# Attention phase: row-max score matmuls rotate over three PSUM banks shared with the max transpose, and are interleaved with the value matmuls

A Trainium2 kernel in raw Bass, reviewed for correctness before it was run.

## The reference

~~~python
import numpy as np
import jax
import jax.numpy as jnp
def _softmax(x, axis=-1):
    return jax.nn.softmax(x, axis=axis)
def _gelu(x):
    return jax.nn.gelu(x, approximate=True)
def _silu(x):
    return jax.nn.silu(x)
def _sigmoid(x):
    return jax.nn.sigmoid(x)
def _layernorm(x, axis=-1, eps=1e-05):
    m = jnp.mean(x, axis=axis, keepdims=True)
    v = jnp.var(x, axis=axis, keepdims=True)
    return (x - m) / jnp.sqrt(v + eps)
def _scatter_add(tgt, idx, src, axis=0):
    return tgt.at[idx].add(src)
def _segment_sum(src, seg, n):
    return jax.ops.segment_sum(src, seg, n)
kernel_name = 'mk_decoder_preln_d1_seqx_r2_f0b5b6'
def setup_inputs(seed: int=0):
    np.random.seed(seed)
    _w = jnp.asarray
    def _rec_inputs():
        import jax
        import jax.numpy as jnp
        _rk = jax.random.key(seed)
        x = 7.22e-05 + 1 * jax.random.normal(jax.random.fold_in(_rk, 1), (2, 2048, 512), jnp.float32)
        _lenS = 2048 - jax.random.randint(jax.random.fold_in(_rk, 7), (2,), 0, max(1, 2048 // 4) + 1, jnp.int32)
        _lenS2 = 77 - jax.random.randint(jax.random.fold_in(_rk, 8), (2,), 0, max(1, 77 // 4) + 1, jnp.int32)
        _ctx_1024P = jax.random.normal(jax.random.fold_in(_rk, 11), (2, 16, 512), jnp.float32)
        _ctx_1024c = jax.random.dirichlet(jax.random.fold_in(_rk, 511), 0.3 * jnp.ones((16,), jnp.float32), (2, 77))
        _ctx_1024t = jnp.einsum('bsk,bkd->bsd', _ctx_1024c, _ctx_1024P)
        _ctx_1024t = _ctx_1024t * jax.lax.rsqrt(jnp.mean(jnp.square(_ctx_1024t)) + 1e-12) * 0.953939
        ctx_1024 = -4.77421e-07 + 0.031248 * (_ctx_1024t + 0.3 * jax.random.normal(jax.random.fold_in(_rk, 611), (2, 77, 512), jnp.float32))
        return (x, ctx_1024)
    x, ctx_1024 = _rec_inputs()
    def _L0_attn_setup():
        import jax, jax.numpy as jnp
        import numpy as np
        B, S, D, H = (4, 1024, 512, 16)
        DK = D // H
        def apply_rope(x, pos, inv_freq):
            sincos = pos[:, :, None].astype(jnp.float32) * inv_freq
            sin = jnp.repeat(jnp.sin(sincos), 2, axis=-1)[:, None]
            cos = jnp.repeat(jnp.cos(sincos), 2, axis=-1)[:, None]
            x_rot = jnp.stack([-x[..., 1::2], x[..., ::2]], axis=-1).reshape(x.shape)
            return x * cos + x_rot * sin
        key = jax.random.key(seed)
        ks = jax.random.split(key, 5)
        scale = 1.0 / np.sqrt(D)
        x = jax.random.normal(ks[0], (B, S, D), dtype=jnp.float32)
        W_q = jax.random.normal(ks[1], (D, D), dtype=jnp.float32) * scale
        W_k = jax.random.normal(ks[2], (D, D), dtype=jnp.float32) * scale
        W_v = jax.random.normal(ks[3], (D, D), dtype=jnp.float32) * scale
        W_o = jax.random.normal(ks[4], (D, D), dtype=jnp.float32) * scale
        return {'x': x, 'W_q': W_q, 'W_k': W_k, 'W_v': W_v, 'W_o': W_o}
    _L0_attn_all = _L0_attn_setup()
    _L0_attn_in = {k: v for k, v in _L0_attn_all.items() if k in ('W_q', 'W_k', 'W_v', 'W_o')}
    del _L0_attn_all
    def _L0_xattn_setup():
        import jax, jax.numpy as jnp
        import numpy as np
        E, T, H, F = (8, 512, 512, 2048)
        key = jax.random.key(seed)
        k1, k2, k3 = jax.random.split(key, 3)
        x = jax.random.normal(k1, (E, T, H), dtype=jnp.float32)
        w1 = jax.random.normal(k2, (E, F, H), dtype=jnp.float32) * (1.0 / np.sqrt(H))
        w2 = jax.random.normal(k3, (E, F, H), dtype=jnp.float32) * (1.0 / np.sqrt(F))
        return {'x': x, 'w1': w1, 'w2': w2}
    _L0_xattn_all = _L0_xattn_setup()
    _L0_xattn_in = {k: v for k, v in _L0_xattn_all.items() if k in ()}
    del _L0_xattn_all
    def _L0_ffn_setup():
        import jax, jax.numpy as jnp
        import numpy as np
        MAX_VAL = 100.0
        key = jax.random.key(seed)
        k1, k2, k3 = jax.random.split(key, 3)
        B, S, D_IN, D_OUT = (4, 4096, 512, 512)
        x = jax.random.normal(k1, (B, S, D_IN), dtype=jnp.float32)
        weights = jax.random.normal(k2, (D_OUT, D_IN), dtype=jnp.float32)
        scale = jnp.ones((D_OUT,), dtype=jnp.float32)
        bias = jax.random.normal(k3, (D_OUT,), dtype=jnp.float32)
        return {'x': x, 'weights': weights, 'scale': scale, 'bias': bias}
    _L0_ffn_all = _L0_ffn_setup()
    _L0_ffn_in = {k: v for k, v in _L0_ffn_all.items() if k in ('weights', 'scale', 'bias')}
    del _L0_ffn_all
    return {'x': x, 'ctx_1024': ctx_1024, 'L0_attn_W_q': _L0_attn_in['W_q'], 'L0_attn_W_k': _L0_attn_in['W_k'], 'L0_attn_W_v': _L0_attn_in['W_v'], 'L0_attn_W_o': _L0_attn_in['W_o'], 'L0_ffn_weights': _L0_ffn_in['weights'], 'L0_ffn_scale': _L0_ffn_in['scale'], 'L0_ffn_bias': _L0_ffn_in['bias']}
def reference(x, ctx_1024, L0_attn_W_q, L0_attn_W_k, L0_attn_W_v, L0_attn_W_o, L0_ffn_weights, L0_ffn_scale, L0_ffn_bias):
    import jax
    import jax.numpy as jnp
    def _L0_attn_ref(x, W_q, W_k, W_v, W_o):
        import jax, jax.numpy as jnp
        import numpy as np
        B, S, D, H = (4, 1024, 512, 16)
        DK = D // H
        def apply_rope(x, pos, inv_freq):
            sincos = pos[:, :, None].astype(jnp.float32) * inv_freq
            sin = jnp.repeat(jnp.sin(sincos), 2, axis=-1)[:, None]
            cos = jnp.repeat(jnp.cos(sincos), 2, axis=-1)[:, None]
            x_rot = jnp.stack([-x[..., 1::2], x[..., ::2]], axis=-1).reshape(x.shape)
            return x * cos + x_rot * sin
        b, s, _ = x.shape
        pos = jnp.arange(s)[None, :]
        inv_freq = 1.0 / 10000.0 ** (jnp.arange(0, DK, 2, dtype=jnp.float32) / DK)
        def proj(W):
            return (x @ W.T).reshape(b, s, H, DK).transpose(0, 2, 1, 3)
        Q = apply_rope(proj(W_q), pos, inv_freq)
        K = apply_rope(proj(W_k), pos, inv_freq)
        V = proj(W_v)
        scores = jnp.einsum('bhqd,bhkd->bhqk', Q, K) / jnp.sqrt(jnp.float32(DK))
        attn = jax.nn.softmax(scores, axis=-1)
        out = jnp.einsum('bhqk,bhkd->bhqd', attn, V)
        out = out.transpose(0, 2, 1, 3).reshape(b, s, D)
        return out @ W_o.T
    def _L0_xattn_ref(x, w1, w2):
        import jax, jax.numpy as jnp
        import numpy as np
        E, T, H, F = (8, 512, 512, 2048)
        h = jnp.einsum('eth,efh->etf', x, w1)
        g = jax.nn.gelu(h, approximate=True)
        out = jnp.einsum('etf,efh->eth', g, w2)
        return out
    def _L0_ffn_ref(x, weights, scale, bias):
        import jax, jax.numpy as jnp
        import numpy as np
        MAX_VAL = 100.0
        w = (weights >= 0.0).astype(x.dtype) * 2.0 - 1.0
        y = jnp.einsum('bsi,oi->bso', x, w)
        y = y * scale + bias
        y = jnp.clip(y, -MAX_VAL, MAX_VAL)
        return y
    x = x + _L0_attn_ref(_layernorm(x, axis=-1), L0_attn_W_q, L0_attn_W_k, L0_attn_W_v, L0_attn_W_o)
    x = x + _L0_xattn_ref(_layernorm(x, axis=-1), ctx_1024, ctx_1024)
    x = x + _L0_ffn_ref(_layernorm(x, axis=-1), L0_ffn_weights, L0_ffn_scale, L0_ffn_bias)
    return x
_drawn_inputs = setup_inputs
def setup_inputs(seed=0):
    import zlib
    import numpy as np
    out = dict(_drawn_inputs(seed))
    spreads = {'L0_ffn_scale': (1.0, 0.2)}
    factors = {}
    for name, (base, spread) in spreads.items():
        noise = np.random.default_rng([zlib.crc32(name.encode()), seed]).standard_normal(out[name].shape)
        drawn = base * np.exp(spread * noise) if base else spread * noise
        out[name] = jnp.asarray(drawn.astype(out[name].dtype))
    for name, factor in factors.items():
        out[name] = (out[name] * factor).astype(out[name].dtype)
    return out
~~~

## The kernel before

This version passed the check below.

Parts that the change does not touch are left out, as marked.

~~~python
from contextlib import ExitStack
import numpy as np
import concourse.bass as bass
from concourse import mybir
F32 = mybir.dt.float32
F16 = mybir.dt.float16
ALU = mybir.AluOpType
ACT = mybir.ActivationFunctionType
AX_X = mybir.AxisListType.X
P = 128
B, S, D = 2, 2048, 512
H = 16
DK = D // H
T = 77
NTOK = B * S
CH = D // P
BLK = 512
TB = BLK // P
NBLK = NTOK // BLK
WS = 64.0
EPS = 1e-5
CLIP = 100.0
SM_SCALE = 1.0 / float(np.sqrt(np.float32(DK)))
KT = S // P
UQ = 1024
NU = B * H * S // UQ
NSTEP = NU * KT
SR = 3 * DK
MR = SR
AHEAD = 22
NP = 8
POOL_TILES = (0, 1, 3, 4, 6, 7, 9, 10, 12, 13)
TBLK = 256
# ... lines 34 to 41 left out
def decoder_layer(nc, x, ctx_in, wq, wk, wv, wo, wf, fscale, fbias, ident_in, cos_in, sin_in, out):
    r_scr = nc.dram_tensor("r_scr", (2, UQ), F32, kind="Internal").ap()
    q_scr = nc.dram_tensor("q_scr", (B, 2, D, S), F16, kind="Internal").ap()
    k_scr = nc.dram_tensor("k_scr", (B, 2, D, S), F16, kind="Internal").ap()
    att_scr = nc.dram_tensor("att_scr", (B, D, S), F32, kind="Internal").ap()
# ... lines 47 to 49 left out
    with ExitStack() as top:
        def sb(name, shape, dt, st=top):
            return st.enter_context(nc.sbuf_tensor(name, shape, dt))
        def sem(name, st=top):
            return st.enter_context(nc.semaphore(name))
        ps = top.enter_context(nc.psum_tensor("ps", [P, 8, 512], F32))
        ident = sb("ident", [P, P], F32)
        v_all = sb("v_all", [P, B * H, KT, DK], F32)
        with ExitStack() as st:
# ... lines 59 to 63 left out
            x_in = [sem(f"x_in{i}", st) for i in range(2)]
            weights(nc, sb, sem, ps, wT, ident, cos, sin, xin, tab_in, x_in, wq, wk, wv, x_t, ident_in, cos_in, sin_in)
            project(nc, sb, sem, ps, wT, ident, v_all, cos, sin, xin, tab_in, x_in, x_t, q_scr, k_scr)
        wT = {"wo": sb("woT", [P, 2, CH, D], F16)}
        wfT = sb("wfT", [P, CH, D], F16)
# ... lines 69 to 71 left out
        fbi = sb("fbi", [P, D], F32)
        late = late_weights(sb, sem, ps, wT, wfT, ctxT, ctxr, ident, fsc, fbi, ctx_in, wo, wf, fscale, fbias, top)
        attend(nc, sb, sem, ps, ident, v_all, q_scr, k_scr, r_scr, att_scr, late)
        tail(nc, sb, sem, ps, wT, wfT, ctxT, ctxr, ident, fsc, fbi, x_s, att_scr, out_s)
def weights(nc, sb, sem, ps, wT, ident, cos, sin, xin, tab_in, x_in, wq, wk, wv, x_t, ident_in, cos_in, sin_in):
    with ExitStack() as st:
# ... lines 78 to 83 left out
        NB = 8
# ... lines 85 to 91 left out
        def in_order(m, a, pattern):
            return a.rearrange(pattern, e=2) if m < 2 else a
        with nc.Block() as block:
            @block.sync
            def _(sp):
                sp.dma_start(ident[:, :], ident_in).then_inc(id_in, 16)
                for i, w in enumerate((wq, wk, wv)):
                    sp.dma_start(wraw[:, i, :, :], w.rearrange("(o p) i -> p o i", p=P)).then_inc(w_in[i], 16)
# ... lines 100 to 104 left out
            def _(pe):
                pe.wait_ge(id_in, 16)
                for j, (m, c) in enumerate(jobs):
# ... lines 108 to 112 left out
                    for o in range(CH):
                        ins = pe.transpose(ps[:, j % NB, o * P:(o + 1) * P], wraw[:, m, o, c * P:(c + 1) * P], ident[:, :])
                    ins.then_inc(turned, 1)
            @block.scalar
# ... lines 117 to 121 left out
            def _(dve):
                for j in range(len(jobs)):
                    dve.wait_ge(hi_done, j + 1)
                    dve.scalar_tensor_tensor(dst(j, 1), src(j), WS, dst(j, 0), ALU.mult, ALU.subtract).then_inc(lo_done, 1)
class late_weights:
    def __init__(self, sb, sem, ps, wT, wfT, ctxT, ctxr, ident, fsc, fbi, ctx_in, wo, wf, fscale, fbias, st):
        self.ps, self.wT, self.wfT, self.ctxT, self.ctxr, self.ident = ps, wT, wfT, ctxT, ctxr, ident
        self.fsc, self.fbi = fsc, fbi
        self.ctx_in, self.w_dram, self.fscale, self.fbias = ctx_in, (wo, wf), fscale, fbias
# ... lines 131 to 151 left out
    def src(self, j):
        bank = self.ps[:, self.bank(j), :]
        return bank.rearrange("p (c t) -> p c t", c=CH)[:, :, 0:T] if self.jobs[j][0] == "ctx" else bank
    def load(self, sp):
        for i, w in enumerate(self.w_dram):
# ... lines 157 to 160 left out
    def turn(self, pe):
        ps, ident = self.ps, self.ident
        for j, (m, c) in enumerate(self.jobs):
            if j == 0:
# ... lines 165 to 172 left out
            for o in range(CH):
                if m == "ctx":
                    ins = pe.transpose(ps[:, self.bank(j), o * P:o * P + T], self.craw[:, c, o * P:(o + 1) * P], ident[0:T, 0:T])
                else:
                    ins = pe.transpose(ps[:, self.bank(j), o * P:(o + 1) * P], self.wraw[:, 0 if m == "wo" else 1, o, c * P:(c + 1) * P],
                                       ident[:, :])
            ins.then_inc(self.turned, 1)
    def high(self, act):
        for j, (m, _) in enumerate(self.jobs):
            act.wait_ge(self.turned, j + 1)
            act.activation(self.dst(j, 0), self.src(j), ACT.Copy, scale=1.0 if m == "wf" else WS).then_inc(self.hi_done, 1)
    def early(self, act, dve):
        if act is not None:
            act.wait_ge(self.c_in, 16)
            for b in range(B):
                act.activation(self.ctxr[:, b, 0, :], self.craw[:, b, :], ACT.Copy, scale=WS).then_inc(self.c_hi, 1)
        if dve is not None:
            dve.wait_ge(self.w_in[1], 16)
            dve.tensor_scalar(self.wraw[:, 1, :, :], self.wraw[:, 1, :, :], 0.0, 0.5, ALU.is_ge, ALU.subtract).then_inc(self.signed, 1)
            for b in range(B):
                dve.wait_ge(self.c_hi, b + 1)
                dve.scalar_tensor_tensor(self.ctxr[:, b, 1, :], self.craw[:, b, :], WS, self.ctxr[:, b, 0, :], ALU.mult, ALU.subtract)
            dve.wait_ge(self.sc_in, 32)
            dve.tensor_scalar(self.fsc[:, :], self.fsc[:, :], 2.0, None, ALU.mult)
    def low(self, dve):
        for j, (m, _) in enumerate(self.jobs):
            if m != "wf":
                dve.wait_ge(self.hi_done, j + 1)
                dve.scalar_tensor_tensor(self.dst(j, 1), self.src(j), WS, self.dst(j, 0), ALU.mult, ALU.subtract).then_inc(self.lo_done, 1)
def project(nc, sb, sem, ps, wT, ident, v_all, cos, sin, xin, tab_in, x_in, x_t, q_scr, k_scr):
    NT = 2 * CH
    with ExitStack() as st:
# ... lines 205 to 213 left out
        EC, OS, OC, ES = range(4)
# ... lines 215 to 244 left out
        with nc.Block() as block:
# ... lines 246 to 270 left out
            def _(dve):
# ... lines 272 to 275 left out
                def variance(i, b):
# ... lines 277 to 280 left out
                    dve.wait_ge(aggr, TB * (n + 1))
                    dve.tensor_scalar(var[:, :], mv[:, :, 1], EPS, None, ALU.add).then_inc(var_ok, 1)
                def inverse(i, b):
                    n = 2 * i + b
                    dve.wait_ge(std_ok, n + 1)
                    dve.reciprocal(rstd[:, :], std[:, :]).then_inc(rstd_ok, 1)
                def normalise(i, b, t):
# ... lines 288 to 290 left out
                    dve.tensor_scalar(xh[:, t, :], xin[:, b, t, :], mv[:, t, 0:1], rstd[:, t:t + 1],
                                      ALU.subtract, ALU.mult).then_inc(normed, 1)
                norm_steps = [[lambda i, b, t=t: statistics(i, b, t)] for t in range(TB)] + [[variance], [], [inverse]] \
                    + [[lambda i, b, t=t: normalise(i, b, t)] for t in range(TB)]
# ... lines 295 to 303 left out
                def rope(i, b, following):
                    n = 2 * i + b
                    for o in range(NT + 3):
                        if o % 2 == 0 and o < NT:
                            g, q = NT * n + o, NT // 2 * n + o // 2
                            dve.wait_ge(raw_ok, g + 1)
                            after(dve, phi, g - 3)
                            after(dve, plo, g - 3)
                            dve.tensor_tensor(prod[:, o // 2 % 2, EC, :], raw[:, o % 4, :], cos[:, bass.ds(i * BLK, BLK)],
                                              ALU.mult).then_inc(ec_ok, 1)
                        if 2 <= o < NT + 2:
                            r = o - 2
# ... lines 316 to 320 left out
                            dve.tensor_tensor(prod[:, r // 2 % 2, into, :], prod[:, r // 2 % 2, into, :], prod[:, r // 2 % 2, other, :],
                                              ALU.add if e else ALU.subtract).then_inc(ro_ok, 1)
                        if o >= 3:
                            r = o - 3
# ... lines 325 to 335 left out
                def two(i, last):
                    low(i, 0)
                    rope(i - 1, 1, (i, 1))
                    low(i, 1)
                    rope(i, 0, None if last else (i + 1, 0))
                with dve.Fori(1, NBLK // 2 - 1) as i:
                    two(i, False)
                two(NBLK // 2 - 1, True)
                rope(NBLK // 2 - 1, 1, None)
            @block.tensor
            def _(pe):
                def turn(i, b):
                    n = 2 * i + b
                    pe.wait_ge(normed, TB * (n + 1))
                    for c in range(CH):
# ... lines 351 to 353 left out
                        for t in range(TB):
                            ins = pe.transpose(ps[:, c % 2, t * P:(t + 1) * P], xh[:, t, c * P:(c + 1) * P], ident[:, :])
                        ins.then_inc(turned, 1)
                def three(dst, lhs, rhs):
# ... lines 358 to 388 left out
            def _(act):
# ... lines 390 to 399 left out
                def split(g, o):
                    act.wait_ge(ro_ok, g + 1)
                    if not (isinstance(g, int) and g < 2):
                        act.wait_ge(stored[o % 2], 16 * (g - o % 2))
                    act.activation(pair[:, o % 2, 0, :], prod[:, o // 2 % 2, (EC, OC)[o % 2], :], ACT.Copy).then_inc(phi, 1)
                def evacuate(i, b, following):
                    n = 2 * i + b
                    for o in range(NT):
# ... lines 408 to 412 left out
                        if o >= 2:
                            split(g - 2, o - 2)
                        if o == 6 and following:
                            root(*following)
                    for t in range(TB):
# ... lines 418 to 427 left out
                def two(i, last):
                    high(i, 0)
                    evacuate(i - 1, 1, (i, 1))
                    high(i, 1)
                    evacuate(i, 0, None if last else (i + 1, 0))
                with act.Fori(1, NBLK // 2 - 1) as i:
                    two(i, False)
                two(NBLK // 2 - 1, True)
                evacuate(NBLK // 2 - 1, 1, None)
            @block.gpsimd
            def _(pool):
                pool.wait_ge(tab_in, 32)
                def body(i, b):
                    n = 2 * i + b
                    for o in range(0, NT, 2):
                        g, q = NT * n + o, NT // 2 * n + o // 2
                        even, odd = raw[:, o % 4, :], raw[:, o % 4 + 1, :]
                        apart(pool, pool_passed, (raw_ok, g + 1), (ro_ok, g - 2))
                        pool.tensor_tensor(prod[:, o // 2 % 2, ES, :], even, sin[:, bass.ds(i * BLK, BLK)], ALU.mult).then_inc(prod_ok, 1)
                        apart(pool, pool_passed, (raw_ok, g + 2), (phi, g - 2), (plo, g - 2))
                        pool.tensor_tensor(prod[:, o // 2 % 2, OS, :], odd, sin[:, bass.ds(i * BLK, BLK)], ALU.mult).then_inc(prod_ok, 1)
                        pool.tensor_tensor(prod[:, o // 2 % 2, OC, :], odd, cos[:, bass.ds(i * BLK, BLK)], ALU.mult).then_inc(prod_ok, 1)
                loop(pool, body)
def attend(nc, sb, sem, ps, ident, v_all, q_scr, k_scr, r_scr, att_scr, late):
    UH = S // UQ
    QT = UQ // P
    KB = S // 512
    HS = UH * KT
    QB = UQ // 4
    NPA = len(POOL_TILES) - 1
    ITER = 2 * HS
    NHEAD = B * H
    UNITS = ITER // KT
    with ExitStack() as st:
        late.buffers(st)
        qs = sb("qs", [MR + 1, 2, S], F16, st)
        ks = sb("ks", [MR + 1, 2, S], F16, st)
        vh = sb("vh", [P, 2, KT, DK], F32, st)
        ones = sb("ones", [P, DK], F32, st)
        psum_p = sb("psum_p", [P, 2, UQ], F32, st)
        pr = sb("pr", [P, NP, UQ], F32, st)
        rmax = sb("rmax", [P, QT, KB], F32, st)
        m8 = sb("m8", [P, QT], F32, st)
        mrow = sb("mrow", [QT, P], F16, st)
        od = sb("od", [P, 2, 2 * QB], F32, st)
        d8 = sb("d8", [P, UQ // P], F32, st)
        r8 = sb("r8", [P, UQ // P], F32, st)
        rb = sb("rb", [P, QB], F32, st)
        on = sb("on", [P, QB], F32, st)
        qk_in = [sem(f"qk_in{i}", st) for i in range(2)]
        init = sem("init", st)
        v_copied = sem("v_copied", st)
        sc = sem("sc", st)
        ex = sem("ex", st)
        pv = sem("pv", st)
        mx = sem("mx", st)
        md = sem("md", st)
        m_all = sem("m_all", st)
        m_t = sem("m_t", st)
        m_r = sem("m_r", st)
        m_in = [sem(f"m_in{i}", st) for i in range(2)]
        ps_p = sem("ps_p", st)
        rs_all = sem("rs_all", st)
        od_ok = sem("od_ok", st)
        d8_in = sem("d8_in", st)
        r8_ok = sem("r8_ok", st)
        r8_out = sem("r8_out", st)
        rb_in = sem("rb_in", st)
        on_ok = sem("on_ok", st)
        at_out = sem("at_out", st)
        passed = sem("passed", st)
        SC, MX, OV, MISC = 0, 4, 6, 7
        def head_of(s):
            return (s // HS) % 2
        def sweep(eng, step):
            for s in range(ITER):
                step(0, s)
            with eng.Fori(1, NHEAD // 2 - 1) as it:
                for s in range(ITER):
                    step(it, s)
            for s in range(ITER):
                step(NHEAD // 2 - 1, s)
        def exists(it, s):
            return not (isinstance(it, int) and ITER * it + s >= NSTEP)
        def adds(tiles, it, s):
            upto = sum(1 for k in tiles if k <= s % KT)
            return (len(tiles) - 1) * (UNITS * it + s // KT) + (max(1, upto - 1) if upto else 0)
        with nc.Block() as block:
            @block.gpsimd
            def _(pool):
                pool.memset(ones[:, :], 1.0).then_inc(init, 1)
                pool.wait_ge(init, 1)
                pool.memset(ks[MR:MR + 1, :, :], 1.0).then_inc(init, 1)
                pool.wait_ge(init, 2)
                def step(it, s):
                    k, u = s % KT, UNITS * it + s // KT
                    if k in POOL_TILES[1:]:
                        n = POOL_TILES.index(k)
                        pool.wait_ge(ex, ITER * it + s + 1)
                        acc = psum_p[:, (s // KT) % 2, :]
                        if n == 1:
                            after(pool, rs_all, u - 1)
                            first = pr[:, (s - k + POOL_TILES[0]) % NP, :]
                        else:
                            after(pool, ps_p, NPA * u + n - 1)
                            first = acc
                        pool.tensor_tensor(acc, first, pr[:, s % NP, :], ALU.add).then_inc(ps_p, 1)
                sweep(pool, step)
            @block.sync
            def _(sp):
                def load(b, i, par):
                    EH = DK // 2
                    for scr, stack, halves in ((q_scr, qs, (0, 1, 0)), (k_scr, ks, (0, 0, 1))):
                        for r, half in enumerate(halves):
                            for e in range(2):
                                r0 = r * DK + e * EH
                                sp.dma_start(stack[r0:r0 + EH, par, :], scr[b, half, bass.ds(e * (D // 2) + (2 * i + par) * EH, EH), :])\
                                    .then_inc(qk_in[par], 16)
                def store_max(v):
                    it, w = v
                    u = 4 * it + w
                    par, uh = w // UH, w % UH
                    sp.wait_ge(m_r, u + 1)
                    sp.dma_start(qs[MR:MR + 1, par, uh * UQ:(uh + 1) * UQ], mrow[:, :]).then_inc(m_in[par], 16)
                def invert(u, p):
                    sp.wait_ge(od_ok, u + 1)
# ... lines 554 to 559 left out
                                     r_scr[p:p + 1, j * QB:(j + 1) * QB].broadcast_to([DK, QB])).then_inc(rb_in, 16)
                def store_att(b, i, w):
                    u = UNITS * (H // 2 * b + i) + w
                    par, uh = w // UH, w % UH
                    invert(u, w % 2)
                    sp.wait_ge(on_ok, u + 1)
                    for j in range(4):
                        q0 = uh * UQ + j * QB
                        sp.dma_start(att_scr[b, bass.ds((2 * i + par) * DK, DK), q0:q0 + QB],
                                     on[j * DK:(j + 1) * DK, :]).then_inc(at_out, 16)
                load(0, 0, 0)
                load(0, 0, 1)
                store_max((0, 0))
                late.load(sp)
                def heads(b, i, last):
                    base = H // 2 * b + i
                    nb, ni = (b + 1, 0) if isinstance(i, int) and i + 1 == H // 2 else (b, i + 1)
                    store_max((base, 1))
                    store_att(b, i, 0)
                    store_max((base, 2))
                    if not last:
                        sp.wait_ge(sc, ITER * base + HS)
                        load(nb, ni, 0)
                    store_att(b, i, 1)
                    store_max((base, 3))
                    store_att(b, i, 2)
                    if not last:
                        store_max((base + 1, 0))
                        sp.wait_ge(sc, ITER * base + 2 * HS)
                        load(nb, ni, 1)
                    store_att(b, i, 3)
                for b in range(B):
                    with sp.Fori(0, H // 2 - 1) as i:
                        heads(b, i, False)
                    heads(b, H // 2 - 1, b == B - 1)
                sp.wait_ge(at_out, 64 * NU)
            @block.tensor
            def _(pe):
                pe.wait_ge(init, 2)
                def maxima(it, s):
                    if not exists(it, s):
                        return
                    a = ITER * it + s
                    par, uh, k = head_of(s), (s // KT) % UH, s % KT
                    if s % HS == 0:
                        pe.wait_ge(qk_in[par], 192 * (it + 1 + (0 if s < ITER else 1)))
                    for j in range(2):
                        idx = 2 * k + j
                        qt, kb = idx // KB, idx % KB
                        after(pe, md, 2 * a + j - 1)
                        q0 = uh * UQ + qt * P
                        pe.matmul(ps[:, MX + j, :], qs[0:SR, par, q0:q0 + P], ks[0:SR, par, kb * 512:(kb + 1) * 512],
                                  start=True, stop=True).then_inc(mx, 1)
                def turn_max(it, s):
                    if s % KT != 1:
                        return
                    v = 4 * it + s // KT
                    if isinstance(v, int) and (v == 0 or v > NU):
                        return
                    pe.wait_ge(m_all, v)
                    after(pe, m_r, v - 1)
                    pe.transpose(ps[0:QT, MISC, 0:P], m8[:, :], ident[:, :]).then_inc(m_t, 1)
                def scores(it, s):
                    g = ITER * it + s
                    par, uh, k = head_of(s), (s // KT) % UH, s % KT
                    if k == 0:
                        pe.wait_ge(m_in[par], 16 * (UH * it + uh + 1))
                    after(pe, ex, g - 1)
                    for j in range(2):
                        q0 = uh * UQ + j * 512
                        ins = pe.matmul(ps[:, SC + 2 * (s % 2) + j, :], ks[:, par, k * P:(k + 1) * P], qs[:, par, q0:q0 + 512],
                                        start=True, stop=True)
                    ins.then_inc(sc, 1)
                def values(it, s):
                    g = ITER * it + s
                    par, k = head_of(s), s % KT
                    if s % HS == 0:
                        pe.wait_ge(v_copied, 2 * it + par + 1)
                    if k == 0:
                        after(pe, od_ok, UNITS * it + s // KT)
                    pe.wait_ge(ex, g + 1)
                    for j in range(4):
                        ins = pe.matmul(ps[DK * j:DK * j + DK, OV, 0:QB], vh[:, par, k, :], pr[:, s % NP, j * QB:(j + 1) * QB],
                                        start=(k == 0), stop=(k == KT - 1), skip_group_check=True,
                                        tile_position=(0, DK * j))
                    if k not in POOL_TILES:
                        ins = row_sums(pr[:, s % NP, :])
                    ins.then_inc(pv, 1)
                    up = (s // KT) % 2
                    if k == KT - 1:
                        pe.wait_ge(ps_p, adds(POOL_TILES, it, s))
                        row_sums(psum_p[:, up, :]).then_inc(rs_all, 1)
                def row_sums(p):
                    for j in range(4):
                        ins = pe.matmul(ps[DK * j:DK * j + DK, OV, QB:2 * QB], ones[:, :], p[:, j * QB:(j + 1) * QB],
                                        start=False, stop=False, skip_group_check=True, tile_position=(0, DK * j))
                    return ins
                def step(it, s):
                    scores(it, s)
                    sa = s + AHEAD
                    maxima(it, sa)
                    turn_max(it, sa)
                    if s >= 1:
                        values(it, s - 1)
                    elif not (isinstance(it, int) and it == 0):
                        values(it - 1, ITER - 1)
                for s in range(AHEAD):
                    maxima(0, s)
                    turn_max(0, s)
                sweep(pe, step)
                values(NHEAD // 2 - 1, ITER - 1)
                pe.wait_ge(ex, NSTEP)
                pe.wait_ge(md, 2 * NSTEP)
                late.turn(pe)
            @block.scalar
            def _(act):
                def evacuate(u, p):
                    act.wait_ge(rs_all, u)
                    after(act, on_ok, u - 2)
                    act.activation(od[:, p, :], ps[:, OV, :], ACT.Copy).then_inc(od_ok, 1)
                def copy(it, par):
                    apart(act, passed, (pv, HS * (2 * it + par - 1)))
                    act.activation(vh[:, par, :, :], v_all[:, 2 * it + par, :, :], ACT.Copy).then_inc(v_copied, 1)
                def step(it, s):
                    g = ITER * it + s
                    act.wait_ge(sc, g + 1)
                    after(act, pv, g - NP + 1)
                    if (s - NP) % KT in POOL_TILES:
                        after(act, ps_p, adds(POOL_TILES, it, s - NP))
                    act.activation(pr[:, s % NP, :], ps[:, SC + 2 * (s % 2):SC + 2 * (s % 2) + 2, :].rearrange("p a n -> p (a n)"),
                                   ACT.Exp, scale=SM_SCALE).then_inc(ex, 1)
                    if s % KT == 0 and not (isinstance(it, int) and g == 0):
                        evacuate(UNITS * it + s // KT, (s // KT - 1) % 2)
                    if s % HS == 11:
                        if s < HS:
                            copy(it, 1)
                        elif not (isinstance(it, int) and it == NHEAD // 2 - 1):
                            copy(it + 1, 0)
                copy(0, 0)
                late.early(act, None)
                sweep(act, step)
                evacuate(NU, 1)
                late.high(act)
            @block.vector
            def _(dve):
                def maxima(it, s):
                    if not exists(it, s):
                        return
                    a = ITER * it + s
                    u = 4 * it + s // KT
                    if s % KT == 0:
                        after(dve, m_all, u)
                    for j in range(2):
                        idx = 2 * (s % KT) + j
                        dve.wait_ge(mx, 2 * a + j + 1)
                        dve.tensor_reduce(rmax[:, idx // KB, idx % KB:idx % KB + 1], ps[:, MX + j, :], AX_X, ALU.max).then_inc(md, 1)
                    if s % KT == KT - 1:
                        dve.wait_ge(md, 2 * a + 2)
                        after(dve, m_t, u)
                        dve.tensor_reduce(m8[:, :], rmax[:, :, :], AX_X, ALU.max).then_inc(m_all, 1)
                def negate(it, s):
                    if s % KT != 2:
                        return
                    v = 4 * it + s // KT
                    if isinstance(v, int) and (v == 0 or v > NU):
                        return
                    dve.wait_ge(m_t, v)
                    q = s // KT - 2
                    if q >= 0:
                        dve.wait_ge(m_in[q // UH], 16 * (UH * it + q % UH + 1))
                    dve.tensor_scalar(mrow[:, :], ps[0:QT, MISC, 0:P], -1.0, None, ALU.mult).then_inc(m_r, 1)
                def invert(it, w):
                    u = UNITS * it + w + 1
                    dve.wait_ge(d8_in, 16 * u)
                    after(dve, r8_out, 16 * (u - 1))
                    dve.reciprocal(r8[:, :], d8[:, :]).then_inc(r8_ok, 1)
                def normalise(it, w):
                    u = UNITS * it + w + 1
                    dve.wait_ge(rb_in, 64 * u)
                    after(dve, at_out, 64 * (u - 1))
                    dve.tensor_tensor(on[:, :], od[:, w % 2, 0:QB], rb[:, :], ALU.mult).then_inc(on_ok, 1)
                def step(it, s):
                    maxima(it, s + AHEAD)
                    negate(it, s + AHEAD)
                    for at, do in ((5, invert), (9, normalise)):
                        if s % KT == at:
                            if s >= KT:
                                do(it, s // KT - 1)
                            elif not (isinstance(it, int) and it == 0):
                                do(it - 1, UNITS - 1)
                for s in range(AHEAD):
                    maxima(0, s)
                    negate(0, s)
                late.early(None, dve)
                sweep(dve, step)
                invert(NHEAD // 2 - 1, 3)
                late.low(dve)
                normalise(NHEAD // 2 - 1, 3)
def tail(nc, sb, sem, ps, wT, wfT, ctxT, ctxr, ident, fsc, fbi, x_s, att_scr, out_s):
    TT = TBLK // P
    NB = NTOK // TBLK
    G = 4
    HC = CH // 2
    with ExitStack() as st:
        xin = sb("xin3", [P, 2, TT, D], F32, st)
        xr = sb("xr", [P, G, TT, D], F32, st)
        aT = sb("aT", [P, 2, CH, TBLK], F32, st)
        aP = sb("aP", [P, 2, 2, CH, TBLK], F16, st)
        xh1 = sb("xh1", [P, TT, D], F32, st)
        xh2 = sb("xh2", [P, TT, D], F32, st)
# ... lines 770 to 797 left out
        A_BANK, C_BANK, D_BANK, H_BANK = 6, 4, 4, 0
        T_BANK = {"D": 0, "B": 2}
        SPLITS = ((0, 0), (1, 0), (0, 1))
        class Slot:
            def __init__(self, k, r):
                self.k, self.r = k, r
            def block(self, off):
                k, r = self.k, self.r - off
                m = G * k + r
                if isinstance(m, int) and not 0 <= m < NB:
                    return None
                return m, r % 2, 2 * k + r // 2, r % G
        def slots(eng, body):
# ... lines 811 to 817 left out
        with nc.Block() as block:
# ... lines 819 to 848 left out
            def _(pe):
                def turn(g, sl, off, src, k):
# ... lines 851 to 854 left out
                    if g == "D":
                        pe.wait_ge(g_ok, min(m + 2, NB) if isinstance(m, int) else m + 2)
                    after(pe, t_lo[g], HC * m)
                    for c in range(CH):
                        for t in range(TT):
                            o = (c % 2) * TBLK + t * P
                            ins = pe.transpose(ps[:, T_BANK[g] + c // 2, o:o + P], src[:, t, c * P:(c + 1) * P], ident[:, :])
                        if c % 2:
                            ins.then_inc(turned[g], 1)
# ... lines 864 to 869 left out
                def body(sl):
# ... lines 871 to 883 left out
                    if blk := sl.block(3):
                        m = blk[0]
                        pe.wait_ge(t_lo["D"], HC * (m + 1))
                        pe.wait_ge(taken["C"], TT * min(m + 2, NB) if isinstance(m, int) else TT * (m + 2))
                        tiles("D", D_BANK, m, lambda t: [(xT2[:, a, c, t * P:(t + 1) * P], wfT[:, c, :])
                                                         for c in range(CH) for a in (0, 1)])
# ... lines 890 to 939 left out
            def _(dve):
# ... lines 941 to 947 left out
                def norm(k, g, m, ring, dst, turned_g):
# ... lines 949 to 954 left out
                    dve.wait_ge(aggr[k], TT * (m + 1))
                    dve.tensor_scalar(var[:, k, :], mv[:, k, :, 1], EPS, None, ALU.add).then_inc(var_ok[k], 1)
                    dve.wait_ge(std_ok[k], m + 1)
                    dve.reciprocal(rstd[:, k, :], std[:, k, :]).then_inc(rstd_ok[k], 1)
                    dve.wait_ge(rstd_ok[k], m + 1)
                    after(dve, turned[turned_g], HC * m)
                    for t in range(TT):
                        dve.tensor_scalar(dst[:, t, :], xr[:, ring, t, :], mv[:, k, t, 0:1], rstd[:, k, t:t + 1],
                                          ALU.subtract, ALU.mult).then_inc(normed[k], 1)
                def body(sl):
                    low("D", sl, 3, xT2)
                    low("B", sl, 1, xT1)
                    if blk := sl.block(2):
                        m, b, i, ring = blk
                        for t in range(TT):
                            dve.wait_ge(tile["C"], TT * m + t + 1)
                            dve.scalar_tensor_tensor(xr[:, ring, t, :], ps[:, C_BANK + t, :], 1.0 / WS, xr[:, ring, t, :],
                                                     ALU.mult, ALU.add).then_inc(taken["C"], 1)
                        norm(1, "C", m, ring, xh2, "D")
                    if blk := sl.block(0):
# ... lines 975 to 977 left out
                        for t in range(TT):
                            dve.wait_ge(tile["A"], TT * m + t + 1)
                            dve.scalar_tensor_tensor(xr[:, ring, t, :], ps[:, A_BANK + t, :], 1.0 / WS, xin[:, b, t, :],
                                                     ALU.mult, ALU.add).then_inc(taken["A"], 1)
                        norm(0, "A", m, ring, xh1, "B")
                    if blk := sl.block(3):
                        m, b, i, _ = blk
                        after(dve, o_out[b], 16 * i)
                        for t in range(TT):
                            dve.wait_ge(tile["D"], TT * m + t + 1)
                            dve.tensor_tensor(y[:, b, t, :], ps[:, D_BANK + t, :], fsc[:, :], ALU.mult).then_inc(taken["D"], 1)
                    if blk := sl.block(1):
                        dve.wait_ge(g_hi, blk[0] + 1)
# ... lines 991 to 993 left out
            def _(pool):
# ... lines 995 to 1000 left out
                def body(sl):
                    attention(sl, -1)
                    if blk := sl.block(3):
                        m, b, i, ring = blk
                        for t in range(TT):
# ... lines 1006 to 1008 left out
                            apart(pool, pool_passed, (biased, n + 1))
                            pool.tensor_scalar(y[:, b, t, :], y[:, b, t, :], CLIP, -CLIP, ALU.min, ALU.max).then_inc(clipped, 1)
                            pool.wait_ge(clipped, n + 1)
                            pool.tensor_tensor(y[:, b, t, :], y[:, b, t, :], xr[:, ring, t, :], ALU.add).then_inc(final, 1)
                attention(Slot(0, 0), 0)
                slots(pool, body)
_INS = ["x", "ctx_1024", "L0_attn_W_q", "L0_attn_W_k", "L0_attn_W_v", "L0_attn_W_o",
        "L0_ffn_weights", "L0_ffn_scale", "L0_ffn_bias"]
def _constants():
    f = np.float32
    ident = np.eye(P, dtype=f)
    inv_freq = f(1.0) / np.power(f(10000.0), np.arange(0, DK, 2, dtype=f) / f(DK)).astype(f)
    angle = (np.arange(S, dtype=f)[None, :] * inv_freq[np.arange(P) % (DK // 2)][:, None]).astype(f)
    return {"ident": ident, "cos": np.cos(angle).astype(f), "sin": np.sin(angle).astype(f)}
def kernel(**inputs):
    import concourse.bacc as _bacc
# ... lines 1025 to 1027 left out
    for name in _INS:
        a = np.ascontiguousarray(inputs[name])
        arrays[f"in_{name}"] = a
        args.append(nc.dram_tensor(f"in_{name}", a.shape, mybir.dt.from_np(a.dtype), kind="ExternalInput").ap())
    for name, a in _constants().items():
        arrays[f"const_{name}"] = a
        args.append(nc.dram_tensor(f"const_{name}", a.shape, mybir.dt.from_np(a.dtype), kind="ExternalInput").ap())
    args.append(nc.dram_tensor("out_0", (B, S, D), F32, kind="ExternalOutput").ap())
# ... lines 1036 to 1039 left out
~~~

## The change

The row-max pass gets a third PSUM bank, so the tensor engine can run further ahead of the vector engine's reductions. The bank that held only the small transpose of the maxima joins the rotation, and the transpose takes a fixed turn in it: slot 4 of the 33 slots per unit, since 33 is a multiple of 3. The two max matmuls of a step are also issued on either side of the value matmuls, which spreads the load on the vector engine. Waits on `md` and `m_r` are recomputed for the new reuse distance.

~~~diff
--- before.py
+++ after.py
@@ -495,9 +495,12 @@
         rb_in = sem("rb_in", st)
         on_ok = sem("on_ok", st)
         at_out = sem("at_out", st)
         passed = sem("passed", st)
-        SC, MX, OV, MISC = 0, 4, 6, 7
+        SC, OV, MX = 0, 6, (4, 5, 7)
+        TURN_AT = 4
+        def mx_bank(i):
+            return MX[(i + (i >= TURN_AT)) % 3]
         def head_of(s):
             return (s // HS) % 2
         def sweep(eng, step):
             for s in range(ITER):
@@ -595,31 +598,35 @@
                 sp.wait_ge(at_out, 64 * NU)
             @block.tensor
             def _(pe):
                 pe.wait_ge(init, 2)
-                def maxima(it, s):
+                def maxima(it, s, j):
                     if not exists(it, s):
                         return
-                    a = ITER * it + s
                     par, uh, k = head_of(s), (s // KT) % UH, s % KT
-                    if s % HS == 0:
+                    if s % HS == 0 and j == 0:
                         pe.wait_ge(qk_in[par], 192 * (it + 1 + (0 if s < ITER else 1)))
-                    for j in range(2):
-                        idx = 2 * k + j
-                        qt, kb = idx // KB, idx % KB
-                        after(pe, md, 2 * a + j - 1)
-                        q0 = uh * UQ + qt * P
-                        pe.matmul(ps[:, MX + j, :], qs[0:SR, par, q0:q0 + P], ks[0:SR, par, kb * 512:(kb + 1) * 512],
-                                  start=True, stop=True).then_inc(mx, 1)
+                    idx = 2 * k + j
+                    qt, kb = idx // KB, idx % KB
+                    u = UNITS * it + s // KT
+                    if idx == TURN_AT + 2:
+                        after(pe, m_r, u)
+                    if idx in (TURN_AT, TURN_AT + 1):
+                        after(pe, md, 2 * KT * u + idx - 1)
+                    else:
+                        after(pe, md, 2 * KT * u + idx - 2)
+                    q0 = uh * UQ + qt * P
+                    pe.matmul(ps[:, mx_bank(idx), :], qs[0:SR, par, q0:q0 + P], ks[0:SR, par, kb * 512:(kb + 1) * 512],
+                              start=True, stop=True).then_inc(mx, 1)
                 def turn_max(it, s):
-                    if s % KT != 1:
+                    if s % KT != TURN_AT // 2 - 1:
                         return
                     v = 4 * it + s // KT
                     if isinstance(v, int) and (v == 0 or v > NU):
                         return
                     pe.wait_ge(m_all, v)
-                    after(pe, m_r, v - 1)
-                    pe.transpose(ps[0:QT, MISC, 0:P], m8[:, :], ident[:, :]).then_inc(m_t, 1)
+                    after(pe, md, 2 * KT * v + (TURN_AT - 2 if exists(it, s) else 0))
+                    pe.transpose(ps[0:QT, MX[TURN_AT % 3], 0:P], m8[:, :], ident[:, :]).then_inc(m_t, 1)
                 def scores(it, s):
                     g = ITER * it + s
                     par, uh, k = head_of(s), (s // KT) % UH, s % KT
                     if k == 0:
@@ -656,16 +663,18 @@
                     return ins
                 def step(it, s):
                     scores(it, s)
                     sa = s + AHEAD
-                    maxima(it, sa)
-                    turn_max(it, sa)
+                    maxima(it, sa, 0)
                     if s >= 1:
                         values(it, s - 1)
                     elif not (isinstance(it, int) and it == 0):
                         values(it - 1, ITER - 1)
+                    maxima(it, sa, 1)
+                    turn_max(it, sa)
                 for s in range(AHEAD):
-                    maxima(0, s)
+                    maxima(0, s, 0)
+                    maxima(0, s, 1)
                     turn_max(0, s)
                 sweep(pe, step)
                 values(NHEAD // 2 - 1, ITER - 1)
                 pe.wait_ge(ex, NSTEP)
@@ -711,9 +720,9 @@
                         after(dve, m_all, u)
                     for j in range(2):
                         idx = 2 * (s % KT) + j
                         dve.wait_ge(mx, 2 * a + j + 1)
-                        dve.tensor_reduce(rmax[:, idx // KB, idx % KB:idx % KB + 1], ps[:, MX + j, :], AX_X, ALU.max).then_inc(md, 1)
+                        dve.tensor_reduce(rmax[:, idx // KB, idx % KB:idx % KB + 1], ps[:, mx_bank(idx), :], AX_X, ALU.max).then_inc(md, 1)
                     if s % KT == KT - 1:
                         dve.wait_ge(md, 2 * a + 2)
                         after(dve, m_t, u)
                         dve.tensor_reduce(m8[:, :], rmax[:, :, :], AX_X, ALU.max).then_inc(m_all, 1)
@@ -726,9 +735,9 @@
                     dve.wait_ge(m_t, v)
                     q = s // KT - 2
                     if q >= 0:
                         dve.wait_ge(m_in[q // UH], 16 * (UH * it + q % UH + 1))
-                    dve.tensor_scalar(mrow[:, :], ps[0:QT, MISC, 0:P], -1.0, None, ALU.mult).then_inc(m_r, 1)
+                    dve.tensor_scalar(mrow[:, :], ps[0:QT, MX[TURN_AT % 3], 0:P], -1.0, None, ALU.mult).then_inc(m_r, 1)
                 def invert(it, w):
                     u = UNITS * it + w + 1
                     dve.wait_ge(d8_in, 16 * u)
                     after(dve, r8_out, 16 * (u - 1))
~~~

## The check

The check is the build for the chip, then a run in the instruction-level simulator with its race detector on. The run must end, and the outputs must be finite and agree with the reference within bounds. The ways it can end:

A. it passes
B. a data race: two accesses to the same memory (SBUF, PSUM or DRAM) that nothing orders, a PSUM bank conflict among them
C. a semaphore race: a wait that different increments can meet, or an increment or clear that is not ordered with a wait and can change what the wait sees
D. deadlock or hang: instructions wait on each other for ever, whether the build finds the cycle, the simulator stops, or the run times out
E. NaN or inf turns up in an output or on the way
F. wrong values: finite, but they differ from the reference by more than the check allows
G. a read of memory that was never written or still holds another tile's data, or an access out of bounds
H. the build refuses the kernel: no space, an operand or instruction that the hardware rules do not allow, or a check of the builder such as low-precision accumulation
I. the chip stops the program with an error

## The review, before the run

**Bank map.** `MX = (4, 5, 7)` does not overlap `SC` (banks 0–3) or `OV` (bank 6). `mx_bank` gives idx 0,1,2,3 → 4,5,7,4. The transpose takes `MX[TURN_AT % 3]` = 5, then idx 4,5,6,7 → 7,4,5,7. idx 31 is slot 32 → bank 7, and the next unit starts again at bank 4. Every slot therefore reuses the bank of the slot three before it, across unit boundaries too. PE and DVE both call `mx_bank(idx)` with the same idx.

**Max matmul over an unread bank.** `md` reaches 32u+i+1 once idx i of unit u is reduced.
- idx 0, 1, 2 replace idx 29, 30, 31 of the unit before. They need 32u−2, 32u−1, 32u, which is `idx - 2`.
- idx 3 replaces idx 0 and needs 32u+1, which matches.
- idx 4 and 5 replace idx 2 and 3. They need 32u+3 and 32u+4, which is the `idx - 1` branch.
- idx 6 replaces the transpose and waits `after(pe, m_r, u)`, the negate with v = u. Its `md` wait of 32u+4 also covers idx 1, which matters in unit 0 where there is no transpose.
- idx 7 and up replace idx−3 and need `idx - 2`.

**Transpose.** `turn_max` runs at k = 1 after `maxima(it, sa, 1)`, so after idx 3. Bank 5 last held idx 1, and the wait is `md` ≥ 32v+2. The dropped `m_r` wait is covered because idx 6 of unit v−1 already waited for that negate. For v = 64 `exists` is false, and the wait is 2048, exactly the total of `md`. `m8` is still guarded by `m_all` and `m_t`.

**Deadlock.** The new edge is PE idx 6 (sa k=3, so s k=13) waiting for the DVE negate at s k=12.
- That negate needs `m_t` from PE step k=11 and, through the preceding `maxima`, both matmuls of PE step k=12. All precede the wait in PE order.
- It also needs an earlier `m_in`. At s=12 that is `store_max((it,0))`, behind a normalise at step 57 of the previous trip.
- At s=28 it is `store_max((it,1))`, behind the normalise at step 9. At s=44 it is `(it,2)`, behind step 25. At s=60 it is `(it,3)`, behind step 41 and `sc` ≥ 64·it+32.
- None depends on later PE work.
- In the prologue, idx 6 of unit 1 (s=19) waits for the negate at s=18. That negate runs in DVE's own prologue, before `late.early`.

**Interleaving.** `values` now sits between the two max matmuls. It waits on `ex`, `od_ok`, `ps_p` and, at the first step of a head, `v_copied`. Those are fed by ACT and Pool from scores already issued, and by normalises many steps back. DVE still receives `mx` in idx order.

**Handover to `late.turn`.** This place deserves the least trust, because the final transpose now uses bank 5 instead of the old `MISC` bank, and the late code's bank choice is not shown. `pe.wait_ge(md, 2 * NSTEP)` covers the reductions in 4, 5 and 7 but not the last negate's read of bank 5. That read is ordered another way. Scores at (15, s=48) wait `m_in[1]` ≥ 16·32, which needs `store_max((15,3))`, which waited `m_r` ≥ 64. The negate is therefore finished long before `late.turn`.

**Other checks.**
- `qk_in` is waited at j == 0, and j = 1 follows in order.
- Max matmuls read rows 0–95 of `qs`, while `store_max` writes row 96.
- All max matmuls use `start=True, stop=True`, so no accumulation group spans the shared banks. By the Trainium skill's PSUM page, `first_mm` clears flags only in its own bank, so the open groups in bank 6 are untouched.
- A 512-column fp32 output fills one bank.
- The arithmetic is unchanged.
- `MISC` has no remaining use in the shown code, and both PE call sites pass `j`.

Chances: A 0.93, B 0.025, C 0.005, D 0.02, E 0.002, F 0.008, G 0.003, H 0.005, I 0.002.

Forecast: A

## The result

The version passed the check.

## Why

The rotation holds because each new user of a bank waits for the last reader of that bank. The slots of one unit, in the tensor engine's order, are idx 0–3, the transpose, then idx 4–31. That makes 33 slots, a multiple of 3, so each unit starts again at bank 4.

**Max matmuls.** `md` is 32u+i+1 once idx i of unit u has been reduced.
- idx 0 takes bank 4 after idx 29 of the unit before and needs 32u−2. `after(pe, md, 2 * KT * u + idx - 2)` gives exactly that.
- idx 4 and 5 come after the transpose, which does not count in `md`. They follow idx 2 and 3 and need 32u+3 and 32u+4, hence the `idx - 1` branch.
- With `idx - 2` there, idx 4 would wait only for 32u+2. It could then write bank 7 while idx 2 was still being reduced.

**Transpose.** It takes bank 5 after idx 1.
- Its wait on `md` is 32v+2. idx 3 had waited only for 32v+1, so without this wait nothing would order the transpose after the reduction of idx 1.
- After the last unit, v is 64 and no max matmuls follow. `(TURN_AT - 2 if exists(it, s) else 0)` then gives 2048, the total of `md`. Asking for 2050 would have hung the tensor engine.

**The matmul after the transpose.** idx 6 reuses bank 5.
- `after(pe, m_r, u)` waits for negate u. Its `md` wait, 32u+4, reaches only up to idx 3, and the vector engine reduces idx 3 before that negate. Without the `m_r` line the matmul could overwrite the maxima before they were read.
- The same line replaces the removed `after(pe, m_r, v - 1)`, since idx 6 of unit v−1 comes before transpose v on the tensor engine.

**No cycle.** In code order, transpose u is in the tensor engine's step k=11, negate u in the vector engine's step k=12, and idx 6 in the tensor engine's step k=13.
- The tensor engine's wait at k=13 is for a vector instruction that needs tensor work from k=12 and before.
- The negate's `m_in` wait is for the store of the row that the previous negate wrote. That store needs the previous negate and, through the sync engine's order, (for later stores) `sc` counts and normalises from earlier steps.
- Had idx 6 asked for `m_r` of u+1, it would have waited for a transpose that stands after it in its own stream.

**Value matmuls between the two max matmuls.** `values` waits on `ex`, `od_ok`, `ps_p` and, at the first step of a head, `v_copied`. The scalar engine and gpsimd feed these, and the one vector semaphore they wait on in the sweep is `on_ok` of u−2, from more than one unit back; the scores behind `ex` are already issued. The vector engine, waiting for the second `mx` of the step, is therefore not what `values` waits for.

**Handover.** Before and after the change, the max pass and the transpose together use banks 4, 5 and 7. `pe.wait_ge(md, 2 * NSTEP)` covers the reductions. The last negate is covered by scores at it=15, s=48, whose `m_in[1]` wait of 512 needs the store that waited for `m_r` of 64.

The evidence does not show the body of `after`, nor the bank choice in `late_weights`. The reading assumes that `after` skips a count that is zero or less. No run with any of these waits left out is shown; the slips above are reasoned, not run.

## On a chip

The simulator pass shows the ordering and the values, but not the gain in speed, and no run on a chip is shown. The Trainium skill's "PSUM — Partial Sum Buffer" says two engines in one bank and quadrant at once raise an error rather than stall; the semaphore waits quoted above, with the vector engine's own waits on `mx` and `m_t`, keep the tensor and vector engines apart in banks 4, 5 and 7 during the attention phase. Left-out code, such as the late weights' choice of bank, rests on nothing shown.

## The review in hindsight

The review was right. The deciding step was writing out the bank of each idx, transpose included, and comparing each wait with the slot three before it. That explains the `idx - 1` branch for idx 4 and 5 and the `m_r` wait at idx 6, the two places where a uniform formula would have failed. It also checked the 2048 for the unit that does not exist.

The deadlock argument placed the new edge at k=13 against the negate at k=12 and followed each of the four `m_in` waits. It named the normalise in front of each row store but not the store's own wait, `sp.wait_ge(m_r, u + 1)`. For `store_max((it, 0))` that is the negate at step 60 of the previous trip, so the link is also backward and the conclusion stands.

The handover to `late.turn` was the place it trusted least, and it closed the last negate's read through the scores at s=48. It could have added that the max pass and the transpose use the same three banks before and after.

## What to carry to other kernels

When a buffer joins a rotation, list every user in issue order, including the odd one that counts on another semaphore, and give each a wait on the count posted by the last reader of the user that held its slot before. Check both sides of the odd user, the wrap into the next unit, and the last unit where the regular users are missing. For every new cross-engine wait, place waiter and producer in code order and follow the producer's own waits until they all lie earlier. On PSUM, order by bank and quadrant rather than by address, as the Trainium skill's "PSUM — Partial Sum Buffer" advises.
